# A change to a kernel

A Trainium2 kernel in Tile for eight cores. Each change is traced through the code before it is run; then its result is given, and at the end why.

## The inputs

From the reference program:

~~~python
kernel_name = 'mk_seq_preln_d1_jaxref_r8_7dd5a8'
~~~

The reference program's inputs, by name, type and shape, before any split over the cores:

~~~text
L0_attn_x: bfloat16 [8, 512, 128]
L0_attn_A: bfloat16 [128, 128]
L0_attn_B: bfloat16 [128, 128]
L0_attn_C: bfloat16 [128, 128]
L0_attn_gamma: bfloat16 [128]
L0_attn_beta: bfloat16 [128]
L0_ffn_Wqkv: bfloat16 [6, 128, 3072]
L0_ffn_q_scale: bfloat16 [6, 64]
L0_ffn_k_scale: bfloat16 [6, 64]
L0_ffn_Wo: bfloat16 [6, 1024, 128]
L0_ffn_ln_g: bfloat16 [6, 128]
L0_ffn_ln_b: bfloat16 [6, 128]
L0_ffn_W1: bfloat16 [6, 128, 682]
L0_ffn_b1: bfloat16 [6, 682]
L0_ffn_W2: bfloat16 [6, 341, 128]
L0_ffn_b2: bfloat16 [6, 128]
~~~

## The kernel

This version passes the check below.

~~~python
import ml_dtypes
import numpy as np
from concourse import mybir
from concourse.bass_isa import ReduceOp
F32 = mybir.dt.float32
BF = mybir.dt.bfloat16
I32 = mybir.dt.int32
ALU = mybir.AluOpType
ACT = mybir.ActivationFunctionType
AX = mybir.AxisListType
DEPTH = 6
S = 512
NB = 2
T = S // NB
DI = 341
CH = [(0, 128), (128, 128), (256, 85)]
EPS = 1e-5
W = 16
J = 4
NH = W // J + 1
SCL = 2.0 ** 24
TINY = 2.0 ** -63
RMAX = 1e12 * 2.0 ** -12
OFF = 40.0
DS, VS, RS, YS = 2.0 ** -70, 2.0 ** -80, 2.0 ** 70, 2.0 ** -60
PRI = 600
NLE = "natural_log_exp_and_others"
def input_shard_spec():
    return {"L0_attn_x": (("core_a", "core_b", "hbm"), None, None)}
def _consts():
    p = np.arange(128)
    ident = np.eye(128)
    cen = np.eye(128) - 1.0 / 128
    avg = np.full((128, 128), 1.0 / 128)
    m32 = np.arange(32)
    ssel = (p[:, None] // 32 == m32[None, :] // 8).astype(float)
    rsel = np.concatenate([p[:, None] == 32 * g + 8 * (p[None, :] // 32) for g in range(4)], 1).astype(float)
    ones = np.ones((128, 64))
    k = p[:, None] % 64
    q = np.arange(96)[None, :]
    mask = np.where((q - k >= 0) & (q - k <= 32), OFF, -1e30)
    mask = np.tile(mask[:, None, :], (1, 2, 1)).reshape(128, 192)
    row = np.zeros((128, T))
    row[0] = 1
    id64 = (k == np.arange(64)[None, :]).astype(float)
    parts = [("ident", ident), ("cen", cen), ("avg", avg), ("ssel", ssel), ("rsel", rsel), ("ones", ones), ("dens", ones * DS), ("id64", id64), ("mask", mask), ("row", row)]
    off = {}
    n = 0
    for name, v in parts:
        off[name] = (n, v.shape[1])
        n += v.shape[1]
    return np.concatenate([v for _, v in parts], 1).astype(ml_dtypes.bfloat16), off
def _rope():
    half = np.arange(0, 64, 2, dtype=np.float64)
    inv = 1.0 / 10000.0 ** (half / 64)
    t = np.arange(S, dtype=np.float64)
    fr = t[None, :] * inv[:, None]
    base = (half + 0.4 * 64) / (1.4 * 64)
    scale = base[:, None] ** ((t[None, :] - S // 2) / 16.0)
    c, s = np.cos(fr), np.sin(fr)
    nrm = 2.0 ** 12
    tab = np.concatenate([8 * nrm * c * scale, 8 * nrm * s * scale, nrm * c / scale, nrm * s / scale], 0)
    sign = np.where((np.arange(128) // 32) % 2 == 1, -1.0, 1.0)[:, None]
    return np.concatenate([tab, sign], 1).astype(np.float32)
def kernel(tc, ins, outs):
    nc = tc.nc
    PE, DV, AC, PL, SP = nc.tensor, nc.vector, nc.scalar, nc.gpsimd, nc.sync
    cst_np, off = _consts()
    cst_d = nc.inline_tensor(cst_np, name="cstb")
    rope_d = nc.inline_tensor(_rope(), name="ropetab")
    tab_d = nc.dram_tensor("tab_d", [DEPTH, 4, 32, 2, S], BF)
    x_in = ins["L0_attn_x"]
    with tc.sbuf_pool(name="k1", bufs=1) as kp, tc.sbuf_pool(name="w2", bufs=2) as wp:
        def C(n):
            o, w = off[n]
            return cst[:, o:o + w]
        cst = kp.tile([128, cst_np.shape[1]], BF, name="cst")
        xT = kp.tile([128, S], BF, name="xT")
        xnp = kp.tile([128, W + S], BF, name="xnp")
        abcT = kp.tile([128, 3, 128], BF, name="abcT")
        vcol = kp.tile([128, 20], F32, name="vcol")
        lnb_bf = kp.tile([128, 6], BF, name="lnb_bf")
        epst = kp.tile([128, 2], F32, name="epst")
        b1r = kp.tile([6, 2 * DI], BF, name="b1r")
        H = [kp.tile([128, J, S // J], BF, name=f"h{b}") for b in range(NH)]
        rope = kp.tile([128, S + 1], F32, name="rope")
        qksc = kp.tile([128, DEPTH, 2], F32, name="qksc")
        flag = kp.tile([1, 1], I32, name="flag")
        cnt = kp.tile([128, 1 + NB], F32, name="cnt")
        tot = kp.tile([128, 1], F32, name="tot")
        good = kp.tile([128, 1], BF, name="good")
        idn = C("ident")
        fetched = {}
        def fetch(l):
            wl = wp.tile([128, 3072], BF, name="wqkv")
            SP.dma_start(wl[:], ins["L0_ffn_Wqkv"][l])
            w1l = wp.tile([128, 2 * DI], BF, name="w1")
            SP.dma_start(w1l[:], ins["L0_ffn_W1"][l])
            wol = wp.tile([128, 8, 128], BF, name="wo")
            SP.dma_start(wol[:], ins["L0_ffn_Wo"][l].rearrange("(a p) d -> p a d", p=128))
            w2l = wp.tile([128, 3, 128], BF, name="w2")
            PL.memset(w2l[64:128, 2, :], 0.0)
            SP.dma_start(w2l[:, 0:2, :], ins["L0_ffn_W2"][l, 0:256].rearrange("(a p) d -> p a d", p=128))
            SP.dma_start(w2l[0:85, 2, :], ins["L0_ffn_W2"][l, 256:341])
            tb = kp.tile([128, 2, S], BF, name="tb")
            for t in range(2):
                PL.tensor_scalar(out=tb[:, t, :], in0=rope[:, 0:S], scalar1=qksc[:, l, t:t + 1], scalar2=None, op0=ALU.mult)
            SP.dma_start(tab_d[l].rearrange("a f t s -> (a f) t s"), tb[:])
            tabs = wp.tile([128, 4, 2, S], BF, name="tabs")
            for i in range(4):
                SP.dma_start(tabs[32 * i:32 * i + 32], tab_d[l].rearrange("a f t s -> f a t s"))
            return wl, tabs, w1l, wol, w2l
        def prep(l, got, proj):
            wl, tabs, w1l, wol, w2l = got
            wqk = wp.tile([128, 2, 4, 2, 128], BF, name="wqk")
            for qk in (1, 0):
                for t in range(2):
                    PL.tensor_copy(
                        wqk[:, qk, :, t, :].rearrange("p j (i f) -> p j i f", i=4),
                        wl[:, 1024 * qk:1024 * qk + 1024].rearrange("p (j i t f) -> p j i t f", j=4, i=4, t=2)[:, :, :, t, :])
            w1g = wp.tile([128, 2, 384], BF, name="w1g")
            b1f = wp.tile([128, 2, 384], BF, name="b1f")
            PL.memset(w1g[:, :, DI:384], 0.0)
            PL.tensor_scalar(out=w1g[:, :, 0:DI], in0=w1l[:].rearrange("p (a c) -> p a c", a=2), scalar1=vcol[:, 2 + l:3 + l], scalar2=None, op0=ALU.mult)
            PL.memset(b1f[:], 0.0)
            for half in range(2):
                pb1 = proj()
                PE.matmul(pb1[0:1, 0:DI], lhsT=idn[0:6, l:l + 1], rhs=b1r[:, half * DI:half * DI + DI], start=True, stop=False)
                PE.matmul(pb1[0:1, 0:DI], lhsT=lnb_bf[:, l:l + 1], rhs=w1l[:, half * DI:half * DI + DI], start=False, stop=True)
                DV.tensor_copy(b1f[0:1, half, 0:DI], pb1[0:1, 0:DI])
            return wl, tabs, wol, w2l, wqk, w1g, b1f
        def layers(hsrc, exact, every):
            with (
                tc.sbuf_pool(name="w1p", bufs=1) as w1p,
                tc.sbuf_pool(name="xp", bufs=2) as xp,
                tc.sbuf_pool(name="rp", bufs=1 if exact else 2) as rp,
                tc.psum_pool(name="pb", bufs=1) as pbig,
                tc.psum_pool(name="pp", bufs=2) as pproj,
            ):
                def big(nm):
                    return pbig.tile([128, 2, 512], F32, name=nm)
                def ff():
                    return big("dp")[:, 0]
                def proj():
                    return pproj.tile([128, 512], F32, name="pj")
                def rstd_of(pc, n, pv):
                    sq = rp.tile([128, n], BF, name=f"lnsq{n}")
                    AC.activation(sq[:], pc, ACT.Square)
                    PE.matmul(pv, lhsT=C("avg"), rhs=sq[:], start=True, stop=True)
                    rs = rp.tile([128, n], F32, name=f"lnrs{n}")
                    AC.activation(rs[:], pv, ACT.Ln, bias=epst[:, 0:1])
                    AC.activation(rs[:], rs[:], ACT.Exp, scale=-0.5)
                    return rs
                if exact:
                    every = [w1p.tile([128, 9, T], BF, name=f"again{b}") for b in range(NB)]
                x1 = w1p.tile([128, S], F32, name="x1")
                Xv = [xp.tile([128, T], F32, name=f"xnew{b}") for b in range(NB)]
                for b in range(NB):
                    cols = slice(b * T, b * T + T)
                    pc = proj()
                    PE.matmul(pc[:, 0:T].rearrange("p (k j) -> p k j", j=J), lhsT=abcT[:, 2, :], rhs=hsrc[:, b * (T // J):(b + 1) * (T // J), :], start=True, stop=False)
                    PE.matmul(pc[:, 0:T], lhsT=C("cen"), rhs=xnp[:, W + b * T:W + b * T + T], start=False, stop=True)
                    rs = rstd_of(pc[:, 0:T], T, pc[:, T:2 * T])
                    tmp = rp.tile([128, T], F32, name="tmp0")
                    x1b = rp.tile([128, T], BF, name="x1b")
                    DV.tensor_tensor(out=tmp[:], in0=pc[:, 0:T], in1=rs[:], op=ALU.mult)
                    DV.tensor_scalar(out=tmp[:], in0=tmp[:], scalar1=vcol[:, 0:1], scalar2=vcol[:, 1:2], op0=ALU.mult, op1=ALU.add)
                    DV.tensor_tensor(out=x1b[:], in0=tmp[:], in1=xT[:, cols], op=ALU.add)
                    PL.tensor_tensor(out=x1[:, cols], in0=tmp[:], in1=xT[:, cols], op=ALU.add)
                    pc = proj()
                    PE.matmul(pc[:, 0:T], lhsT=C("cen"), rhs=x1b[:], start=True, stop=True)
                    rs = rstd_of(pc[:, 0:T], T, pc[:, T:2 * T])
                    DV.tensor_tensor(out=Xv[b][:], in0=pc[:, 0:T], in1=rs[:], op=ALU.mult)
                def shifted(b, src, before, nm):
                    t = xp.tile([128, T + 1], BF, name=f"{nm}{b}")
                    if b == 0:
                        PL.memset(t[64:128, 0:1], 0.0)
                    else:
                        DV.tensor_copy(t[64:128, 0:1], before[64:128, T - 1:T])
                    DV.tensor_copy(t[64:128, 1:T + 1], src[64:128, :])
                    AC.activation(t[0:64, 0:T], src[0:64, :], ACT.Copy)
                    return t
                def load_w(l):
                    return prep(l, fetched.pop(l, None) or fetch(l), proj)
                WLS = {}
                RES = [[None] * NB for _ in range(DEPTH + 1)]
                MID = [[None] * NB for _ in range(DEPTH)]
                RES[0] = Xv
                rots = {}
                vals = {}
                def front(l, b):
                    wl, tabs, wol, w2l, wqk, w1g, b1f = WLS[l]
                    t0 = b * T
                    X = RES[l]
                    with tc.high_priority(offset=PRI):
                        xs = shifted(b, X[b], X[b - 1] if b else None, "xsa")
                    rots[l, b, "xs"] = xs
                    parts = {}
                    rs = []
                    for sg in range(2):
                        sqs = {}
                        for qk in (1, 0):
                            sb = rp.tile([128, 2, 2, T], BF, name=f"qsb{qk}{sg}")
                            sq = rp.tile([128, 2, 2, T], BF, name=f"qsq{qk}")
                            for jj in range(2):
                                pj = proj()
                                for t in range(2):
                                    PE.matmul(pj[:, t * T:t * T + T], lhsT=wqk[:, qk, 2 * sg + jj, t, :], rhs=xs[:, 0:T], start=True, stop=True)
                                AC.activation(sb[:, jj].rearrange("p t c -> p (t c)"), pj[:], ACT.Copy)
                                (PL if qk else DV).tensor_tensor(out=sq[:, jj], in0=sb[:, jj], in1=sb[:, jj], op=ALU.mult)
                            parts[sg, qk], sqs[qk] = sb, sq
                        pss = proj()
                        for t in range(2):
                            for qk in (1, 0):
                                for jj in range(2):
                                    m = 32 * (2 * qk + jj)
                                    PE.matmul(pss[m:m + 32, 0:T], lhsT=C("ssel"), rhs=sqs[qk][:, jj, t, :], start=(t == 0), stop=(t == 1),
                                              skip_group_check=True, tile_position=(0, m))
                        lr = rp.tile([128, T], F32, name="lr")
                        AC.activation(lr[:], pss[:, 0:T], ACT.Ln, scale=SCL, bias=epst[:, 1:2])
                        r = rp.tile([128, T], BF, name="r")
                        AC.activation(r[:], lr[:], ACT.Exp, scale=-0.5)
                        DV.tensor_scalar(out=r[:], in0=r[:], scalar1=RMAX, scalar2=None, op0=ALU.min)
                        rs.append(r)
                    values(l, b)
                    for sg in range(2):
                        pr = big("dd").rearrange("p a (j c) -> p (a j) c", j=2)
                        for qk in (1, 0):
                            for jj in range(2):
                                g = 2 * qk + jj
                                PE.matmul(pr[:, g], lhsT=C("rsel")[:, 128 * g:128 * g + 128], rhs=rs[sg][:], start=True, stop=True)
                        for qk in (1, 0):
                            sb = parts[sg, qk]
                            t1 = rp.tile([128, 2, 2, T], BF, name="t1")
                            t2 = rp.tile([128, 2, 2, T], BF, name="t2")
                            o = (rp if qk else w1p).tile([128, 2, 2, T], BF, name=f"rot{qk}{b}{sg}")
                            DV.tensor_tensor(out=t1[:], in0=sb[:], in1=tabs[:, 2 * qk, :, t0:t0 + T][:, None].to_broadcast([128, 2, 2, T]), op=ALU.mult)
                            DV.tensor_tensor(out=t2[:], in0=sb[:], in1=tabs[:, 2 * qk + 1, :, t0:t0 + T][:, None].to_broadcast([128, 2, 2, T]), op=ALU.mult)
                            DV.tensor_tensor(out=t1[:], in0=t1[:], in1=t2[:, :, ::-1, :], op=ALU.add)
                            DV.tensor_tensor(out=o[:], in0=t1[:], in1=pr[:, 2 * qk:2 * qk + 2][:, :, None].to_broadcast([128, 2, 2, T]), op=ALU.mult)
                            rots[l, b, sg, qk] = o
                def values(l, b):
                    wl, tabs, wol, w2l, wqk, w1g, b1f = WLS[l]
                    xs = rots[l, b, "xs"]
                    wv = wl[:, 2048:3072].rearrange("c (j e d) -> c j e d", j=4, e=4)
                    vals[l, b] = []
                    for g in range(T // 64):
                        pv = proj()
                        for h in range(2):
                            PE.matmul(pv[64 * h:64 * h + 64, :].rearrange("k (j u d) -> k j u d", j=4, u=2),
                                      lhsT=xs[:, 64 * g:64 * g + 64],
                                      rhs=wv[:, :, 0::3, :] if h == 0 else wv[:, :, 1:3, :],
                                      start=True, stop=True)
                        v = rp.tile([128, 8, 64], BF, name=f"v{b}{g}")
                        AC.activation(v[:].rearrange("p a d -> p (a d)"), pv[:], ACT.Copy, scale=1.0 if exact else VS)
                        vals[l, b].append(v)
                def scores(l, b, sg):
                    NG = T // 64
                    q, k = rots[l, b, sg, 0], rots[l, b, sg, 1]
                    pieces = [(k, vals[l, b][g], g, 64 * g, 0, min(96, T - 64 * g)) for g in range(NG)]
                    tiles = [pieces[0:2], pieces[2:4]]
                    if b > 0:
                        tiles[0] = [(rots[l, b - 1, sg, 1], vals[l, b - 1][-1], NG - 1, 0, 64, 32)] + tiles[0]
                    pts = []
                    raw = []
                    if exact:
                        mx = w1p.tile([128, 2, 2, T], F32, name="mx")
                        DV.memset(mx[:], -3e38)
                    for ti, tl in enumerate(tiles):
                        sp = big("sp")
                        co = 0
                        places = []
                        for pi, (kt, v, kg, q0, m0, n) in enumerate(tl):
                            for u in range(2):
                                for h in range(2):
                                    PE.matmul(sp[64 * h:64 * h + 64, u, co:co + 2 * n].rearrange("p (j q) -> p j q", j=2),
                                              lhsT=C("id64")[64 * u:64 * u + 64, :],
                                              rhs=C("mask").rearrange("p (j q) -> p j q", j=2)[64 * u:64 * u + 64, :, m0:m0 + n],
                                              start=(pi == 0), stop=False, skip_group_check=True, tile_position=(64 * u, 64 * h))
                            places.append((kt, v, kg, q0, co, n))
                            co += 2 * n
                        for (kt, v, kg, q0, c, n) in places:
                            for j in range(2):
                                for t in range(2):
                                    for i in range(4):
                                        u = i // 2
                                        h = (i % 2) ^ u
                                        PE.matmul(sp[64 * h:64 * h + 64, u, c + j * n:c + j * n + n],
                                                  lhsT=kt[32 * i:32 * i + 32, j, t, 64 * kg:64 * kg + 64],
                                                  rhs=q[32 * i:32 * i + 32, j, t, q0:q0 + n],
                                                  start=False, stop=(t == 1), skip_group_check=True,
                                                  tile_position=(32 * i, 64 * h))
                        pt = rp.tile([128, 2, 448], BF, name=f"pt{ti}{sg}")
                        if exact:
                            sf = w1p.tile([128, 2, 448], F32, name=f"sf{ti}")
                            DV.memset(sf[:], -3e38)
                            DV.tensor_copy(sf[:, :, 0:co], sp[:, :, 0:co])
                            sm = w1p.tile([128, 2, 448], F32, name="sm")
                            sr = w1p.tile([128, 2, 448], F32, name="sr")
                            DV.memset(sm[:], -3e38)
                            DV.tensor_copy(sm[64:128, :, 0:co], sf[64:128, :, 0:co])
                            PL.partition_all_reduce(sr[:].rearrange("p u c -> p (u c)"), sm[:].rearrange("p u c -> p (u c)"), 128, ReduceOp.max)
                            PL.partition_all_reduce(sr[0:64].rearrange("p u c -> p (u c)"), sf[0:64].rearrange("p u c -> p (u c)"), 64, ReduceOp.max)
                            for (kt, v, kg, q0, c, n) in places:
                                DV.tensor_tensor(out=mx[:, :, :, q0:q0 + n], in0=mx[:, :, :, q0:q0 + n],
                                                 in1=sr[:, :, c:c + 2 * n].rearrange("p u (j q) -> p u j q", j=2), op=ALU.max)
                            raw.append((sf, pt, places))
                        else:
                            AC.activation(pt[:, :, 0:co], sp[:, :, 0:co], ACT.Exp)
                        for (kt, v, kg, q0, c, n) in places:
                            pts.append((pt, v, q0, c, n))
                    for sf, pt, places in raw:
                        for (kt, v, kg, q0, c, n) in places:
                            for u in range(2):
                                sv = sf[:, u, c:c + 2 * n].rearrange("p (j q) -> p j q", j=2)
                                DV.tensor_tensor(out=sv, in0=sv, in1=mx[:, u, :, q0:q0 + n], op=ALU.subtract)
                                AC.activation(pt[:, u, c:c + 2 * n], sf[:, u, c:c + 2 * n], ACT.Exp)
                    return pts
                def weighted(sg, pts, ot):
                    dn = big("dd")
                    for pi, (pt, v, q0, c, n) in enumerate(pts):
                        for jj in range(2):
                            for u in range(2):
                                for p in range(2):
                                    h = p ^ u
                                    PE.matmul(dn[64 * p:64 * p + 64, u, jj * T + q0:jj * T + q0 + n],
                                              lhsT=C("ones" if exact else "dens")[64 * h:64 * h + 64, 0:64],
                                              rhs=pt[64 * h:64 * h + 64, u, c + jj * n:c + jj * n + n],
                                              start=(pi == 0 and jj == 0), stop=True, skip_group_check=True,
                                              tile_position=(64 * h, 64 * p))
                    AC.activation(dn[:], dn[:], ACT.Ln)
                    rd = rp.tile([128, 2, 512], BF, name="rden")
                    AC.activation(rd[:], dn[:], ACT.Exp, scale=-1.0)
                    po = big("dp")
                    for pi, (pt, v, q0, c, n) in enumerate(pts):
                        for jj in range(2):
                            for u in range(2):
                                for p in range(2):
                                    h = p ^ u
                                    PE.matmul(po[64 * p:64 * p + 64, u, jj * T + q0:jj * T + q0 + n],
                                              lhsT=v[64 * h:64 * h + 64, 2 * (2 * sg + jj) + u, :],
                                              rhs=pt[64 * h:64 * h + 64, u, c + jj * n:c + jj * n + n],
                                              start=(pi == 0 and jj == 0), stop=True, skip_group_check=True,
                                              tile_position=(64 * h, 64 * p))
                    DV.scalar_tensor_tensor(out=ot[:, sg].rearrange("p u j t -> p u (j t)"), in0=rd[:],
                                            scalar=1.0 if exact else RS, in1=po[:], op0=ALU.mult, op1=ALU.mult)
                def back(l, b):
                    ot = w1p.tile([128, 2, 2, 2, T], BF, name=f"ot{b}")
                    p0 = scores(l, b, 0)
                    weighted(0, p0, ot)
                    p1 = scores(l, b, 1)
                    weighted(1, p1, ot)
                    with tc.high_priority(offset=PRI):
                        wol = WLS[l][2]
                        py = ff()
                        for a in range(8):
                            j, u = a // 2, a % 2
                            PE.matmul(py[:, 0:T], lhsT=wol[:, a, :], rhs=ot[:, j // 2, u, j % 2, :], start=(a == 0), stop=(a == 7))
                        Xm = xp.tile([128, T], F32, name=f"xm{b}")
                        DV.scalar_tensor_tensor(out=Xm[:], in0=py[:, 0:T], scalar=1.0 if exact else YS, in1=RES[l][b][:], op0=ALU.mult, op1=ALU.add)
                        MID[l][b] = Xm
                def ffn(l, b):
                    wl, tabs, wol, w2l, wqk, w1g, b1f = WLS[l]
                    Xm = MID[l]
                    with tc.high_priority(offset=PRI):
                        xs = shifted(b, Xm[b], Xm[b - 1] if b else None, "xsf")
                        pc = ff()
                        PE.matmul(pc[:, 0:T], lhsT=C("cen"), rhs=xs[:, 0:T], start=True, stop=True)
                        rs = rstd_of(pc[:, 0:T], T, pc[:, T:2 * T])
                        xn = rp.tile([128, T], BF, name="xn")
                        DV.tensor_tensor(out=xn[:], in0=pc[:, 0:T], in1=rs[:], op=ALU.mult)
                        hh = rp.tile([128, 3 * T], BF, name="hh")
                        ge = rp.tile([128, 3 * T], BF, name="ge")
                        def up(o, half, ci):
                            PE.matmul(o, lhsT=b1f[:, half, 128 * ci:128 * ci + 128], rhs=C("row"), start=True, stop=False)
                            PE.matmul(o, lhsT=w1g[:, half, 128 * ci:128 * ci + 128], rhs=xn[:], start=False, stop=True)
                        g = big("dp").rearrange("p a c -> p (a c)")
                        for ci in range(3):
                            up(g[:, ci * T:ci * T + T], 1, ci)
                        up(g[:, 3 * T:], 0, 2)
                        AC.activation(ge[:], g[:, 0:3 * T], ACT.Gelu)
                        ld = AC.preload_act_table_set(NLE)
                        tc.keep_in_program_order(ld)
                        for ci in range(2):
                            up(g[:, ci * T:ci * T + T], 0, ci)
                        DV.tensor_tensor(out=hh[:, 0:2 * T], in0=g[:, 0:2 * T], in1=ge[:, 0:2 * T], op=ALU.mult)
                        DV.tensor_tensor(out=hh[:, 2 * T:], in0=g[:, 3 * T:], in1=ge[:, 2 * T:], op=ALU.mult)
                        py = ff()
                        for ci in range(3):
                            PE.matmul(py[:, 0:T], lhsT=w2l[:, ci, :], rhs=hh[:, ci * T:ci * T + T], start=(ci == 0), stop=(ci == 2))
                        Xn = xp.tile([128, T], F32, name=f"xnew{b}")
                        DV.scalar_tensor_tensor(out=Xn[:], in0=py[:, 0:T], scalar=vcol[:, 14 + l:15 + l], in1=Xm[b][:], op0=ALU.add, op1=ALU.add)
                    RES[l + 1][b] = Xn
                def finish(b):
                    xo = rp.tile([128, T], BF, name="xo")
                    DV.tensor_tensor(out=xo[:], in0=RES[DEPTH][b][:], in1=x1[:, b * T:b * T + T], op=ALU.add)
                    ps = proj()
                    for m in range(2):
                        PE.matmul(ps[:, m * 128:m * 128 + 128], lhsT=xo[:, m::2], rhs=idn, start=True, stop=True)
                    mine = every[b][:, 8, :]
                    AC.activation(mine[:, 0:T], ps[:, 0:T], ACT.Copy)
                    if not exact:
                        fin = rp.tile([128, T], BF, name="fin")
                        DV.tensor_scalar(out=fin[:], in0=xo[:], scalar1=0.0, scalar2=0.0, op0=ALU.mult, op1=ALU.is_equal)
                        DV.tensor_reduce(out=cnt[:, 1 + b:2 + b], in_=fin[:], axis=AX.X, op=ALU.add)
                        if b == NB - 1:
                            DV.tensor_copy(mine[:, T:T + 1 + NB], cnt[:])
                    n = every[b].shape[2]
                    with tc.collective(replica_groups=[list(range(8))], shared_outs=[every[b][:, 0:8, :]], sems=1) as cc:
                        (recv,) = cc.sems
                        cc.remote_dma_broadcast_einops(every[b][:, 0:8, :], mine, remote_sem=recv, repeat="R p f -> S p R f")
                        cc.wait_inc(recv, 16, acquire=[every[b][:, 0:8, :]])
                    SP.dma_start(outs[0].rearrange("r (b p m) d -> b p r (m d)", b=NB, m=2)[b], every[b][:, 0:8, 0:T])
                WLS[0] = load_w(0)
                if exact:
                    for l in range(DEPTH):
                        if l:
                            WLS[l] = load_w(l)
                        for b in range(NB):
                            for task in (front, back, ffn):
                                task(l, b)
                    for b in range(NB):
                        finish(b)
                else:
                    for l in range(DEPTH + 1):
                        for task, dl, b in ((front, 0, 0), (ffn, 1, 1), (back, 0, 0), (front, 0, 1), (ffn, 0, 0), (back, 0, 1)):
                            if 0 <= l - dl < DEPTH:
                                task(l - dl, b)
                                if task is ffn and l - dl == DEPTH - 1:
                                    finish(b)
                            if task is ffn and dl and l + 1 < DEPTH:
                                WLS[l + 1] = load_w(l + 1)
        with (
            tc.sbuf_pool(name="s1", bufs=1) as sp1,
            tc.psum_pool(name="ps0", bufs=4) as pone0,
        ):
            def one():
                return pone0.tile([128, 512], F32, name="one0")
            xt = sp1.tile([128, 4, 128], BF, name="xt")
            AC.preload_act_table_set(NLE)
            SP.dma_start(xt[:], x_in[0].rearrange("(p m) d -> p m d", m=4))
            AC.dma_start(cst[:, 0:384], cst_d[:, 0:384])
            abc = sp1.tile([128, 3, 128], BF, name="abc")
            for i, n in enumerate("BAC"):
                AC.dma_start(abc[:, "ABC".index(n), :], ins["L0_attn_" + n][:, :])
            AC.dma_start(cst[:, 384:], cst_d[:, 384:])
            qk12 = sp1.tile([12, 2, 2, 32], BF, name="qk12")
            for i, n in enumerate("qk"):
                SP.dma_start(qk12[:, i], ins[f"L0_ffn_{n}_scale"].rearrange("l (t f) -> (l t) f", t=2)[:, None, :].to_broadcast([12, 2, 32]))
            SP.dma_start(rope[:], rope_d[:, :])
            vec = sp1.tile([20, 128], BF, name="vec")
            SP.dma_start(vec[0:1, :], ins["L0_attn_gamma"][None, :])
            SP.dma_start(vec[1:2, :], ins["L0_attn_beta"][None, :])
            SP.dma_start(vec[2:8, :], ins["L0_ffn_ln_g"][:, :])
            SP.dma_start(vec[8:14, :], ins["L0_ffn_ln_b"][:, :])
            SP.dma_start(vec[14:20, :], ins["L0_ffn_b2"][:, :])
            SP.dma_start(b1r[:], ins["L0_ffn_b1"][:, :])
            DV.memset(epst[:, 0:1], EPS)
            DV.memset(epst[:, 1:2], TINY)
            DV.memset(xnp[:, 0:W], 0.0)
            ps = one()
            for m in range(4):
                PE.matmul(ps[:, m * 128:m * 128 + 128], lhsT=xt[:, m, :], rhs=idn, start=True, stop=True)
            DV.tensor_copy(xT[:].rearrange("f (p m) -> f m p", m=4), ps[:].rearrange("f (m p) -> f m p", m=4))
            pc = one()
            PE.matmul(pc[:], lhsT=C("cen"), rhs=xT[:], start=True, stop=True)
            sq = sp1.tile([128, S], BF, name="sq0")
            AC.activation(sq[:], pc[:], ACT.Square)
            pv = one()
            PE.matmul(pv[:], lhsT=C("avg"), rhs=sq[:], start=True, stop=True)
            rs = sp1.tile([128, S], F32, name="rs0")
            AC.activation(rs[:], pv[:], ACT.Ln, bias=epst[:, 0:1])
            AC.activation(rs[:], rs[:], ACT.Exp, scale=-0.5)
            DV.tensor_tensor(out=xnp[:, W:], in0=pc[:], in1=rs[:], op=ALU.mult)
            ps = one()
            PE.matmul(ps[:, 0:128], lhsT=abc[:, 0, :], rhs=idn, start=True, stop=True)
            PE.matmul(ps[:, 128:256], lhsT=abc[:, 1, :], rhs=idn, start=True, stop=True)
            PE.matmul(ps[:, 256:384], lhsT=abc[:, 2, :], rhs=C("cen"), start=True, stop=True)
            DV.tensor_copy(abcT[:].rearrange("p a b -> p (a b)"), ps[:, 0:384])
            ps = one()
            PE.matmul(ps[:, 0:20], lhsT=vec[0:20, :], rhs=idn[0:20, 0:20], start=True, stop=True)
            DV.tensor_copy(vcol[:], ps[:, 0:20])
            DV.tensor_copy(lnb_bf[:], vcol[:, 8:14])
            ps = one()
            PE.matmul(ps[:, 0:12], lhsT=qk12[:].rearrange("k q d f -> k (q d f)"), rhs=idn[0:12, 0:12], start=True, stop=True)
            DV.tensor_copy(qksc[:].rearrange("p a b -> p (a b)"), ps[:, 0:12])
            DV.tensor_tensor(out=qksc[:, :, 1], in0=qksc[:, :, 1], in1=rope[:, S:S + 1].to_broadcast([128, DEPTH]), op=ALU.mult)
            fetched[0] = fetch(0)
            prev = None
            N = S // J
            for b in range(NH):
                ph = one()
                PE.matmul(ph[:].rearrange("p (j k) -> p j k", j=J), lhsT=abcT[:, 1, :],
                          rhs=xnp[:, J * b:J * b + S].rearrange("p (k j) -> p j k", j=J),
                          start=True, stop=False, skip_group_check=True)
                for j in range(J):
                    sl = ph[:, j * N:j * N + N]
                    if prev is not None:
                        PE.matmul(sl, lhsT=abcT[:, 0, :], rhs=prev, start=False, stop=True, skip_group_check=True)
                    AC.activation(H[b][:, j, :], sl, ACT.Tanh)
                    prev = H[b][:, j, :]
            ld = AC.preload_act_table_set(NLE)
            tc.keep_in_program_order(ld)
            df = sp1.tile([128, N - 1], F32, name="df")
            DV.tensor_tensor(out=df[:], in0=H[-2][:, J - 1, 1:N], in1=H[-1][:, J - 1, 0:N - 1], op=ALU.subtract)
            DV.tensor_tensor(out=df[:], in0=df[:], in1=df[:], op=ALU.mult)
            DV.tensor_scalar(out=df[:], in0=df[:], scalar1=2.0 ** -14, scalar2=None, op0=ALU.is_le)
            DV.tensor_reduce(out=cnt[:, 0:1], in_=df[:], axis=AX.X, op=ALU.add)
        every = [kp.tile([128, 9, T + 4 * b], BF, name=f"every{b}") for b in range(NB)]
        DV.memset(every[1][:, 8, T + 1 + NB:], 0.0)
        layers(H[-1][:].rearrange("p j k -> p k j"), False, every)
        with tc.psum_pool(name="pf", bufs=1) as pf:
            ps = pf.tile([1, 1], F32, name="pfin")
            DV.tensor_reduce(out=tot[:], in_=every[1][:, 0:8, T:T + 1 + NB], axis=AX.XY, op=ALU.add)
            DV.tensor_scalar(out=good[:], in0=tot[:], scalar1=float(8 * (S // J - 1 + S)), scalar2=None, op0=ALU.is_equal)
            PE.matmul(ps[:], lhsT=C("ones")[:, 0:1], rhs=good[:], start=True, stop=True)
            DV.tensor_scalar(out=flag[:], in0=ps[:], scalar1=128.0, scalar2=None, op0=ALU.not_equal)
        bad = nc.values_load(flag[0:1, 0:1], min_val=0, max_val=1, skip_runtime_bounds_check_because="the flag is a comparison result")
        with tc.If(bad != 0):
            HX = kp.tile([128, S // J, J], BF, name="hx")
            with tc.psum_pool(name="psx", bufs=1) as px:
                ph = px.tile([128, 512], F32, name="phx")
                PE.matmul(ph[:], lhsT=abcT[:, 1, :], rhs=xnp[:, W:], start=True, stop=False, skip_group_check=True)
                hx = HX[:].rearrange("p k j -> p (k j)")
                for i in range(S):
                    if i:
                        PE.matmul(ph[:, i:i + 1], lhsT=abcT[:, 0, :], rhs=hx[:, i - 1:i], start=False, stop=True, skip_group_check=True)
                    AC.activation(hx[:, i:i + 1], ph[:, i:i + 1], ACT.Tanh)
            layers(HX[:], True, None)
~~~

## The check

Each version is built for the chip and then run in the instruction-level simulator with its race detector on. The run must end, and the outputs must be finite and agree with the reference within bounds. A version can fail by a data race, a semaphore race, a deadlock, NaN or inf, wrong values, a read of memory that it has not written, or a refusal by the build. The simulator fills memory that was never written with NaN and refuses most reads of bytes that still belong to an earlier tile. Tile gives a tile its slot at its first write; tiles of one tag take their slots in the order in which the code first writes them, while other ready work may be reordered; a deadlock over slots is found when the kernel is built. The race detector takes semaphore waits and drains, with what follows from them, as order. Queue order serves between TensorE's matmuls and transposes, except in the row-tile case below; on another engine it does not order a compute instruction's write after an earlier compute instruction's read, whatever the distance. It also counts as data races, when nothing orders them, two engines on one PSUM bank and 32-partition quadrant, reads included; two matmuls from different row tiles of one tiling mode into one bank and quadrant; and two Pool instructions in which different Q7 cores both read or both write the same 16 partitions, the cores being counted from each operand's start partition. A wait on an engine's compute instruction covers its earlier compute instructions. Most reads of SBUF or PSUM bytes last written under another tensor's name are refused, padding included.

## Change 1, to the kernel above

~~~diff
--- before.py
+++ after.py
@@ -40,10 +40,11 @@
     q = np.arange(96)[None, :]
     mask = np.where((q - k >= 0) & (q - k <= 32), OFF, -1e30)
     mask = np.tile(mask[:, None, :], (1, 2, 1)).reshape(128, 192)
-    row = np.zeros((128, T))
-    row[0] = 1
+    drop = np.eye(128)
+    drop[127] = -1
+    drop[:, 127] = 0
     id64 = (k == np.arange(64)[None, :]).astype(float)
-    parts = [("ident", ident), ("cen", cen), ("avg", avg), ("ssel", ssel), ("rsel", rsel), ("ones", ones), ("dens", ones * DS), ("id64", id64), ("mask", mask), ("row", row)]
+    parts = [("ident", ident), ("cen", cen), ("avg", avg), ("ssel", ssel), ("rsel", rsel), ("ones", ones), ("dens", ones * DS), ("id64", id64), ("mask", mask), ("drop", drop)]
     off = {}
     n = 0
     for name, v in parts:
@@ -81,6 +82,7 @@
         vcol = kp.tile([128, 20], F32, name="vcol")
         lnb_bf = kp.tile([128, 6], BF, name="lnb_bf")
         epst = kp.tile([128, 2], F32, name="epst")
+        last = kp.tile([6, DEPTH, 128], BF, name="last")
         b1r = kp.tile([6, 2 * DI], BF, name="b1r")
         H = [kp.tile([128, J, S // J], BF, name=f"h{b}") for b in range(NH)]
         rope = kp.tile([128, S + 1], F32, name="rope")
@@ -112,23 +114,17 @@
             return wl, tabs, w1l, wol, w2l
         def prep(l, got, proj):
             wl, tabs, w1l, wol, w2l = got
-            wqk = wp.tile([128, 2, 4, 2, 128], BF, name="wqk")
-            for qk in (1, 0):
-                for t in range(2):
-                    PL.tensor_copy(
-                        wqk[:, qk, :, t, :].rearrange("p j (i f) -> p j i f", i=4),
-                        wl[:, 1024 * qk:1024 * qk + 1024].rearrange("p (j i t f) -> p j i t f", j=4, i=4, t=2)[:, :, :, t, :])
+            fold = wp.tile([128, 128], BF, name="fold")
+            PL.tensor_scalar(out=fold[:], in0=C("drop"), scalar1=vcol[:, 2 + l:3 + l], scalar2=None, op0=ALU.mult)
+            PL.tensor_copy(fold[:, 127:128], lnb_bf[:, l:l + 1])
             w1g = wp.tile([128, 2, 384], BF, name="w1g")
-            b1f = wp.tile([128, 2, 384], BF, name="b1f")
             PL.memset(w1g[:, :, DI:384], 0.0)
-            PL.tensor_scalar(out=w1g[:, :, 0:DI], in0=w1l[:].rearrange("p (a c) -> p a c", a=2), scalar1=vcol[:, 2 + l:3 + l], scalar2=None, op0=ALU.mult)
-            PL.memset(b1f[:], 0.0)
             for half in range(2):
                 pb1 = proj()
-                PE.matmul(pb1[0:1, 0:DI], lhsT=idn[0:6, l:l + 1], rhs=b1r[:, half * DI:half * DI + DI], start=True, stop=False)
-                PE.matmul(pb1[0:1, 0:DI], lhsT=lnb_bf[:, l:l + 1], rhs=w1l[:, half * DI:half * DI + DI], start=False, stop=True)
-                DV.tensor_copy(b1f[0:1, half, 0:DI], pb1[0:1, 0:DI])
-            return wl, tabs, wol, w2l, wqk, w1g, b1f
+                PE.matmul(pb1[:, 0:DI], lhsT=last[:, l, :], rhs=b1r[:, half * DI:half * DI + DI], start=True, stop=False)
+                PE.matmul(pb1[:, 0:DI], lhsT=fold[:], rhs=w1l[:, half * DI:half * DI + DI], start=False, stop=True)
+                DV.tensor_copy(w1g[:, half, 0:DI], pb1[:, 0:DI])
+            return wl, tabs, wol, w2l, w1g
         def layers(hsrc, exact, every):
             with (
                 tc.sbuf_pool(name="w1p", bufs=1) as w1p,
@@ -154,6 +150,9 @@
                 if exact:
                     every = [w1p.tile([128, 9, T], BF, name=f"again{b}") for b in range(NB)]
                 x1 = w1p.tile([128, S], F32, name="x1")
+                XN = [w1p.tile([128, T], BF, name=f"xn{b}") for b in range(NB)]
+                for b in range(NB):
+                    PL.memset(XN[b][96:128, :], 1.0)
                 Xv = [xp.tile([128, T], F32, name=f"xnew{b}") for b in range(NB)]
                 for b in range(NB):
                     cols = slice(b * T, b * T + T)
@@ -189,7 +188,8 @@
                 rots = {}
                 vals = {}
                 def front(l, b):
-                    wl, tabs, wol, w2l, wqk, w1g, b1f = WLS[l]
+                    wl, tabs, wol, w2l, w1g = WLS[l]
+                    wqk = wl[:, 0:2048].rearrange("p (a j i t f) -> p a j i t f", a=2, j=4, i=4, t=2)
                     t0 = b * T
                     X = RES[l]
                     with tc.high_priority(offset=PRI):
@@ -205,7 +205,7 @@
                             for jj in range(2):
                                 pj = proj()
                                 for t in range(2):
-                                    PE.matmul(pj[:, t * T:t * T + T], lhsT=wqk[:, qk, 2 * sg + jj, t, :], rhs=xs[:, 0:T], start=True, stop=True)
+                                    PE.matmul(pj[:, t * T:t * T + T], lhsT=wqk[:, qk, 2 * sg + jj, :, t, :], rhs=xs[:, 0:T], start=True, stop=True)
                                 AC.activation(sb[:, jj].rearrange("p t c -> p (t c)"), pj[:], ACT.Copy)
                                 (PL if qk else DV).tensor_tensor(out=sq[:, jj], in0=sb[:, jj], in1=sb[:, jj], op=ALU.mult)
                             parts[sg, qk], sqs[qk] = sb, sq
@@ -240,7 +240,7 @@
                             DV.tensor_tensor(out=o[:], in0=t1[:], in1=pr[:, 2 * qk:2 * qk + 2][:, :, None].to_broadcast([128, 2, 2, T]), op=ALU.mult)
                             rots[l, b, sg, qk] = o
                 def values(l, b):
-                    wl, tabs, wol, w2l, wqk, w1g, b1f = WLS[l]
+                    wl, tabs, wol, w2l, w1g = WLS[l]
                     xs = rots[l, b, "xs"]
                     wv = wl[:, 2048:3072].rearrange("c (j e d) -> c j e d", j=4, e=4)
                     vals[l, b] = []
@@ -360,20 +360,19 @@
                         DV.scalar_tensor_tensor(out=Xm[:], in0=py[:, 0:T], scalar=1.0 if exact else YS, in1=RES[l][b][:], op0=ALU.mult, op1=ALU.add)
                         MID[l][b] = Xm
                 def ffn(l, b):
-                    wl, tabs, wol, w2l, wqk, w1g, b1f = WLS[l]
+                    wl, tabs, wol, w2l, w1g = WLS[l]
                     Xm = MID[l]
                     with tc.high_priority(offset=PRI):
                         xs = shifted(b, Xm[b], Xm[b - 1] if b else None, "xsf")
                         pc = ff()
                         PE.matmul(pc[:, 0:T], lhsT=C("cen"), rhs=xs[:, 0:T], start=True, stop=True)
                         rs = rstd_of(pc[:, 0:T], T, pc[:, T:2 * T])
-                        xn = rp.tile([128, T], BF, name="xn")
-                        DV.tensor_tensor(out=xn[:], in0=pc[:, 0:T], in1=rs[:], op=ALU.mult)
+                        xn = XN[b]
+                        DV.tensor_tensor(out=xn[0:127], in0=pc[0:127, 0:T], in1=rs[0:127], op=ALU.mult)
                         hh = rp.tile([128, 3 * T], BF, name="hh")
                         ge = rp.tile([128, 3 * T], BF, name="ge")
                         def up(o, half, ci):
-                            PE.matmul(o, lhsT=b1f[:, half, 128 * ci:128 * ci + 128], rhs=C("row"), start=True, stop=False)
-                            PE.matmul(o, lhsT=w1g[:, half, 128 * ci:128 * ci + 128], rhs=xn[:], start=False, stop=True)
+                            PE.matmul(o, lhsT=w1g[:, half, 128 * ci:128 * ci + 128], rhs=xn[:], start=True, stop=True)
                         g = big("dp").rearrange("p a c -> p (a c)")
                         for ci in range(3):
                             up(g[:, ci * T:ci * T + T], 1, ci)
@@ -458,6 +457,8 @@
             DV.memset(epst[:, 0:1], EPS)
             DV.memset(epst[:, 1:2], TINY)
             DV.memset(xnp[:, 0:W], 0.0)
+            DV.memset(last[:], 0.0)
+            DV.tensor_copy(last[:, :, 127], idn[0:6, 0:6])
             ps = one()
             for m in range(4):
                 PE.matmul(ps[:, m * 128:m * 128 + 128], lhsT=xt[:, m, :], rhs=idn, start=True, stop=True)
~~~

### Trace

1. Hunks, in order.
 - `_consts`: `row` (256 columns) becomes `drop` (128 columns), the last part of `cst`.
 - `kp` gains `last` [6, 6, 128] BF.
 - `prep`: tags `wqk` and `b1f` go and `fold` [128,128] comes. `w1g` is now filled from PSUM tag `pj`. The result tuple has five members.
 - `layers`: `w1p` gains `xn0`, `xn1`, with partitions 96 to 127 set to 1.0.
 - `front`: `wqk` becomes a view of `wl`, and the stationary operand becomes `wqk[:, qk, 2 * sg + jj, :, t, :]`.
 - `values`, `ffn`: new unpacking. `xn` is written on 127 partitions only, and `up` is one matmul.
 - Setup: `last` is zeroed and column 127 is filled.

2. Algebra of `drop`. After `drop[127] = -1` and `drop[:, 127] = 0`, entry (k,m) for m<127 is 1 at k=m, -1 at k=127, else 0. Entry (127,127) is 0. `fold` scales row k by `vcol[k, 2+l]`, which is g_k, and then column 127 receives `lnb_bf[:, l]`. With `lhsT=fold`, output row m is the sum over k of fold[k,m]·w1l[k].
 - m=0: g_0 w_0 − g_127 w_127.
 - m=126: g_126 w_126 − g_127 w_127.
 - m=127: the sum of b_k w_k over all 128 channels, k=127 included.
 The other matmul uses `last[:, l, :]`, nonzero only at (l,127), so it adds `b1r[l]` to row 127 and zero elsewhere. Row 127 is therefore the full bias.

3. Is dropping channel 127 exact? `pc` is the product with `cen`, the identity minus 1/128. Its entries 127/128 and −1/128 are exact in bf16, so each column of `pc` sums to zero over 128 partitions up to fp32 rounding. `rs` comes from `avg`, the same value on every partition. Hence xn_127 equals minus the sum of the other 127, and g_127 w_127 xn_127 is what the subtracted term supplies. The identity holds before rounding.

4. Does the rounding grow too far? The 127 bf16 values no longer sum to minus the true xn_127. The mismatch is about sqrt(127) roundings of 2^-9 relative size, multiplied by one weight row. That is about the same variance as the existing rounding of 128 products, and rounding the differences in `w1g` adds a similar amount. The up-projection error rises by a factor below about two, from a bf16 base. The values stay of order one and nothing cancels strongly. The bounds are not printed, so a small risk remains, but no gross error.

5. Who writes partition 127 of `xn`? `PL.memset(XN[b][96:128, :], 1.0)` covers 96 to 127: a quadrant start and 32 partitions. `DV.tensor_tensor(out=xn[0:127], ...)` then overwrites 0 to 126 and leaves 127 at 1.0. The two writes overlap on 96 to 126, so Tile orders Vector after Pool, and the matmul waits for Vector, hence for the memset too. For l=0, 3 and 5 nothing else touches row 127. Each b has its own tile, and the next layer's write waits for the previous `up` matmuls through the access history. In the exact branch `layers` runs anew and the memset is repeated. No unwritten byte is read.

6. Operands of that Vector op: one PSUM input `pc[0:127, 0:T]`, one SBUF input `rs[0:127]`, both starting at 0, and a bf16 output in SBUF. The Trainium skill's PSUM page allows at most one PSUM tensor input for a Vector instruction, which is met.

7. `last`: `DV.memset(last[:], 0.0)` writes all 6×6×128, then `DV.tensor_copy(last[:, :, 127], idn[0:6, 0:6])` writes [6,6] with step 128. `idn` is `cst[:, 0:128]`, loaded by the earlier line `AC.dma_start(cst[:, 0:384], ...)`, so the dependency exists. Column l of partition l gets 1, as step 2 needs. Two Vector writes to one tile are a tracked write after write.

8. `C("drop")` lies in `cst[:, 384:]`, loaded by the second DMA in setup before `prep` is traced. No printed line still uses `C("row")`. `off` is recomputed from the parts, so the width follows.

9. Pool writes to `fold` in `prep`: `tensor_scalar` to `fold[:]`, then `tensor_copy` to `fold[:, 127:128]`. Both start at partition 0 with 128 partitions, so each Q7 core rewrites its own 16, and Tile tracks the pair. The matmul follows the copy. Neither Pool instruction touches PSUM: the PSUM result is taken out by `DV.tensor_copy(w1g[:, half, 0:DI], pb1[:, 0:DI])`.

10. `w1g` coverage: columns 341 to 383 of both halves come from `PL.memset(w1g[:, :, DI:384], 0.0)`, columns 0 to 340 from the two Vector copies. `up` with ci=2 reads 256 to 383, all written. The pad outputs are 0, Gelu gives 0, and `hh` rows 85 to 127 of the third chunk meet the rows of `w2l` already zeroed from 64 and then loaded to 84.

11. PSUM group in `pb1`: the first matmul has K=6, M=128, `start=True`; the second K=128, M=128, `start=False`. Both write the same 128 partitions × 341 columns, 1364 bytes of one bank, so the clear covers all four quadrants and the second adds. Matmuls complete in program order. A six-row operand sits at row position 0 beside a full-array one; these are not two row tiles of one tiling mode. `up` with a lone `start=True, stop=True` is a complete group in each 256-column half of a bank. A later group's clear erases bits, not data, and nothing accumulates afterwards.

12. The weights view. `wl[:, 0:2048]` splits as a=2, j=4, i=4, t=2, f=32, and 2·4·4·2·32 = 2048. For qk=1, sg=1, jj=1, t=1 the start is 1024+3·256+32 = 1824, then four runs of 32 stepping 64, ending at 2047. The removed copy put (i,f) at column 32i+f from the same source, so the column order agrees. Is a stationary operand of shape [128,4,32] legal? The SBUF page describes an operand as a start plus step/count pairs of a 4-D layout, with dim 0 the partitions; two free dims fit, and 128 columns match the 128 output partitions. Whether the builder insists on one flat free dim is not printed.

13. Lifetimes. `wl` is read until `front(l,1)`. `load_w(l+1)` runs in step l after `ffn(l-1,1)`; with two slots, `wl` of l+1 takes that of l−1, whose last reader `front(l-1,1)` was issued in step l−1. `w1g` of l+1 needs `ffn(l-1,1)`, issued just before; that task uses `dp` and `sp`-independent tiles, not `pj`, so the Vector copy holding a `pj` slot waits on nothing behind it. `fold` is freed once its two matmuls are done. The slot order has no cycle.

14. Space: two `wqk` (8192 bytes) and two `b1f` (3072) go; two `fold` (512) and `last` (1536) come; `cst` loses 256. `xn` merely moves pool. The total shrinks.

15. Weighing. No fault was found. The riskiest new access is the two-dimensional stationary operand, whose shape is closed by `rearrange("p (a j i t f) -> p a j i t f", a=2, j=4, i=4, t=2)` giving 128 columns in the right order; after it, the added rounding. The forecast is that the version passes, with a builder refusal or tight bounds as the remaining risk.

Verdict before the run: it passes the check (chance of passing: 85 in 100).

### Result

The version was refused by the build.

~~~text
AssertionError: matmul: the stationary operand (lhsT) lowers to [[3072, 128], [64, 4], [1, 32]], which must be a [K, M] pattern with exactly one free dimension (got 3 dims including the partition dim); slice or rearrange lhsT so its free dims merge (the compiler back end: "RHS AP can only have one free dimension")
~~~

## Trying a fix

Step 12 asked whether the builder insists on one flat free dimension, and it does. The `[3072, 128]` in the message is the row step and partition count of `wl`; `[64, 4]` and `[1, 32]` are the four runs in `wqk[:, qk, 2 * sg + jj, :, t, :]`, which cannot merge because of the gaps between them.

~~~diff
--- before.py
+++ after.py
@@ -206,5 +206,7 @@
                                 pj = proj()
                                 for t in range(2):
-                                    PE.matmul(pj[:, t * T:t * T + T], lhsT=wqk[:, qk, 2 * sg + jj, :, t, :], rhs=xs[:, 0:T], start=True, stop=True)
+                                    for i in range(4):
+                                        PE.matmul(pj[32 * i:32 * i + 32, t * T:t * T + T], lhsT=wqk[:, qk, 2 * sg + jj, i, t, :],
+                                                  rhs=xs[:, 0:T], start=True, stop=True, tile_position=(0, 32 * i))
                                 AC.activation(sb[:, jj].rearrange("p t c -> p (t c)"), pj[:], ACT.Copy)
                                 (PL if qk else DV).tensor_tensor(out=sq[:, jj], in0=sb[:, jj], in1=sb[:, jj], op=ALU.mult)
~~~

Each stationary operand is now one run of 32 columns, and run i lands on partitions 32i to 32i+31, the order the removed copy gave. All four are column tiles over the full 128 rows, the form `pss` already uses, so no row tiles meet. Each group opens and closes in its own quadrant and fills 256 columns. Four times as many projection matmuls add no storage. A hidden second refusal or tight rounding bounds remain as modest risks. Chance of passing: 86 in 100.

The patched version passed the check.

The run confirms that one-run stationary slices satisfy the build and that `fold`, `last` and the 127-row `xn` stay within the bounds; the patched version was not run on a chip. The patch cures the fault for the check and keeps the view without its Pool copies. It gives up the single 128-column matmul: each projection becomes four column-tile matmuls. No other printed stationary operand has this slip.

## Why change 1 failed

The rule that decides the case comes from the message: a stationary operand is a [K, M] pattern whose free dimensions must merge into one. Runs merge only where the outer step equals the length of the inner run, and here the starts lie two runs apart. Before the change, the packed tile protected these lines: its copies laid i and f side by side, so each slice was one run.

On a chip. The build refuses this version, so no program exists and nothing reaches a chip.

The trace in hindsight. Step 12 went wrong. It derived the right pattern, left the builder's rule open, and leaned on the SBUF page's 4-D tensor layout, which describes engine operands in general. Step 15 counted the 128 columns as closing the shape, but a column count does not show that the dimensions merge.

The printed code gave a hint: the passing kernel spends four Pool copies per layer only to make those 128 columns adjacent, and every stationary slice in it has one constant step, `xo[:, m::2]` included. The moving operand in `values`, `wv[:, :, 0::3, :]`, is by contrast multi-dimensional. The Trainium skill's tensor-engine page points the same way: it gives fast weight load four chunks of 32 columns and one column step.

Step 13 holds: the loop issues `front(l-1,1)` in step l−1, before that load, and the two slots of the tag keep the order. The patched version still reads `wl` directly, so it rests on that step too. Step 14's 8192 bytes for `wqk` are right, and the patched version saves them as well. Its "`xn` merely moves pool" misses the exact branch, where `rp` has one buffer and `xn` grows from 512 to 1024 bytes per partition; the total still shrinks.

To carry over. When a matmul's stationary operand becomes a strided view instead of a packed copy, write out its step and count pairs and check that the free dimensions merge into one; a matching column count is not enough.
